# A change to a kernel

A Trainium2 kernel in raw Bass. Each change is traced through the code before it is run; then its result is given, and at the end why.

## The inputs

From the reference program:

~~~python
kernel_name = 'mk_lm_tower_d1_tok_ids512_r4_a945ba'
~~~

The reference program's inputs, by name, type and shape:

~~~text
x: int32 [16, 128]
mask_BS_f1_0: float32 [16, 128]
fside_BS_emb: float32 [16, 128]
L0_tok_pos: float32 [128, 128]
L0_tok_g1: float32 [128]
L0_tok_b1: float32 [128]
L0_tok_conv_w: float32 [3, 128, 256]
L0_tok_conv_b: float32 [256]
L0_tok_g2: float32 [128]
L0_tok_b2: float32 [128]
L0_attn_Wq: float32 [128, 128]
L0_attn_Wk: float32 [128, 128]
L0_attn_Wv: float32 [128, 128]
L0_ffn_Wr: float32 [128, 16]
L0_ffn_br: float32 [16]
L0_ffn_W1: float32 [16, 128, 256]
L0_ffn_b1: float32 [16, 256]
L0_ffn_W2: float32 [16, 256, 128]
L0_ffn_b2: float32 [16, 128]
~~~

## The kernel

This version passes the check below.

~~~python
from contextlib import ExitStack
import concourse.bass as bass
from concourse import mybir
F32 = mybir.dt.float32
BF16 = mybir.dt.bfloat16
I32 = mybir.dt.int32
U32 = mybir.dt.uint32
ALU = mybir.AluOpType
ACT = mybir.ActivationFunctionType
AX_X = mybir.AxisListType.X
P = 128
LN_EPS = 1e-5
Q_THRESH = K_THRESH = 0.25
V_THRESH = 0.3
MASK_THRESH = 0.1
TOPK_FLOOR = 1e-9
TOPK = 2
RSQRT_SEED = float(0x5F3759DF)
ROW = 132
ROW_PLACE = 128
def tower_kernel(nc, x, emb, pos, g1, b1, conv_w, conv_b, g2, b2, Wq, Wk, Wv, Wr, br, W1, fb1, W2, fb2, out):
    SEQS, L = x.shape
    ROWS_EMB, D = emb.shape
    TAPS = conv_w.shape[0]
    EXPERTS, _, HID = W1.shape
    assert L == P and D == P and HID == 2 * P
    T = SEQS * L
    GS = 4
    GROUPS = SEQS // GS
    N = GS * L
    PAD = TAPS - 1
    REGION = T + P
    DUMMY = EXPERTS * REGION
    SLOTS = DUMMY + P
    FULL = TOPK * T // P
    TILES = FULL + EXPERTS
    U = 16
    assert TILES % U == 0
    NOWHERE = 1 << 20
    slots = nc.dram_tensor("slots", [SLOTS, ROW], F32).ap()
    parts = nc.dram_tensor("parts", [TOPK * T, D], F32).ap()
    with ExitStack() as ctx:
        def sb(name, shape, dt=F32):
            return ctx.enter_context(nc.sbuf_tensor(name, shape, dt))
        def sem(name):
            return ctx.enter_context(nc.semaphore(name))
        bank = [ctx.enter_context(nc.psum_tensor(f"bank{i}", [P, 512], F32)) for i in range(8)]
        ids_i = sb("ids_i", [SEQS, L], I32)
        ids_f = sb("ids_f", [SEQS, 4, L])
        ids_b = sb("ids_b", [SEQS, L], BF16)
        emb_sb = sb("emb_sb", [ROWS_EMB, D])
        pos_sb = sb("pos_sb", [P, D])
        rows4 = sb("rows4", [4, P])
        cols4 = sb("cols4", [P, 4])
        convw_sb = sb("convw_sb", [P, TAPS, 2 * D])
        wqkv = sb("wqkv", [P, 3, D])
        wqkvT = sb("wqkvT", [P, 3, D])
        g2_bc = sb("g2_bc", [P, D])
        b2_bc = sb("b2_bc", [P, D])
        wr_sb = sb("wr_sb", [P, EXPERTS])
        br_row = sb("br_row", [1, EXPERTS])
        ones_row = sb("ones_row", [1, P])
        w1_sb = sb("w1_sb", [P, EXPERTS, HID])
        w2_sb = sb("w2_sb", [P, EXPERTS, 2, D])
        fb1_bc = sb("fb1_bc", [P, EXPERTS, HID])
        fb2_bc = sb("fb2_bc", [P, EXPERTS, D])
        ident = sb("ident", [P, P])
        ident_b = sb("ident_b", [P, P], BF16)
        ones_b = sb("ones_b", [P, P], BF16)
        before_b = sb("before_b", [P, P], BF16)
        causal = sb("causal", [P, P])
        part_id = sb("part_id", [P, 1])
        expert_id = sb("expert_id", [P, EXPERTS])
        region_at = sb("region_at", [P, EXPERTS])
        tile_id = sb("tile_id", [P, FULL])
        zero_rows = sb("zero_rows", [P, ROW])
        onehot = sb("onehot", [ROWS_EMB, GROUPS, N])
        work_a = sb("work_a", [P, GROUPS, N])
        work_b = sb("work_b", [P, GROUPS, N])
        work_c = sb("work_c", [P, GROUPS, N])
        work_d = sb("work_d", [P, GROUPS, N])
        x1T = sb("x1T", [P, GROUPS, GS, PAD + L])
        h0 = sb("h0", [P, GROUPS, N])
        h1 = sb("h1", [P, GROUPS, N])
        spike_q = sb("spike_q", [P, GROUPS, N], BF16)
        spike_k = sb("spike_k", [P, GROUPS, N], BF16)
        spike_v = sb("spike_v", [P, GROUPS, N], BF16)
        routed = sb("routed", [P, GROUPS, N], BF16)
        stage = sb("stage", [P, TOPK, GROUPS, GS, ROW])
        LNS = 4
        stats = sb("stats", [P, LNS, GROUPS, GS, 6])
        mean_var = sb("mean_var", [P, LNS * GROUPS, GS, 2])
        rs_work = sb("rs_work", [P, 10, LNS * GROUPS, GS])
        logits = sb("logits", [P, GROUPS * GS, EXPERTS])
        top8 = sb("top8", [P, GROUPS * GS, 8])
        top8_at = sb("top8_at", [P, GROUPS * GS, 8], U32)
        chosen = sb("chosen", [P, GROUPS, TOPK, GS * EXPERTS])
        chosen_b = sb("chosen_b", [P, GROUPS, GS * EXPERTS], BF16)
        group_sum = sb("group_sum", [P, GROUPS, EXPERTS])
        chosen_sum = sb("chosen_sum", [P, GROUPS + 1, EXPERTS], BF16)
        rank_of = sb("rank_of", [P, GROUPS, TOPK, GS * EXPERTS])
        slot_f = sb("slot_f", [P, GROUPS, TOPK * GS])
        slot_of = sb("slot_of", [P, GROUPS, TOPK, GS], I32)
        shifted = sb("shifted", [P, GROUPS * GS, EXPERTS])
        exps = sb("exps", [P, GROUPS * GS, EXPERTS])
        top_shifted = sb("top_shifted", [P, GROUPS * GS, TOPK])
        top_exps = sb("top_exps", [P, GROUPS * GS, TOPK])
        top_probs = sb("top_probs", [P, GROUPS * GS, TOPK])
        w_work = sb("w_work", [P, 5, GROUPS * GS])
        w_top = sb("w_top", [P, GROUPS * GS, TOPK])
        count_i = sb("count_i", [P, EXPERTS], I32)
        tiles_i = sb("tiles_i", [P, EXPERTS], I32)
        tiles_f = sb("tiles_f", [P, EXPERTS])
        zeros_e = sb("zeros_e", [P, EXPERTS])
        tiles_upto = sb("tiles_upto", [P, EXPERTS])
        skip_rows = sb("skip_rows", [P, EXPERTS])
        done_before = sb("done_before", [P, FULL, EXPERTS])
        skipped = sb("skipped", [P, FULL, EXPERTS])
        tile_expert = sb("tile_expert", [P, FULL])
        tile_w = sb("tile_w", [P, FULL], I32)
        tile_skip = sb("tile_skip", [P, FULL])
        tile_row_f = sb("tile_row_f", [P, FULL])
        tile_row = sb("tile_row", [P, FULL], I32)
        tail_row = sb("tail_row", [P, EXPERTS], I32)
        xt = sb("xt", [P, U, ROW])
        xtT = sb("xtT", [P, 2, P])
        hid = sb("hid", [P, 2, HID])
        act_h = sb("act_h", [P, 2, HID])
        act_hT = sb("act_hT", [P, 2, HID])
        y_sb = work_a[:].rearrange("p g (s d) -> p (g s) d", d=D)
        ids_in, emb_in, rows_in, conv_in, qkv_in = map(sem, ("ids_in", "emb_in", "rows_in", "conv_in", "qkv_in"))
        gb2_in, router_in, w1_in, w2_in, fb_in = map(sem, ("gb2_in", "router_in", "w1_in", "w2_in", "fb_in"))
        consts_ready = sem("consts_ready")
        pool_chain, dve_chain = sem("pool_chain"), sem("dve_chain")
        ids_ready, ids_spread, onehot_ready = map(sem, ("ids_ready", "ids_spread", "onehot_ready"))
        cols_psum, cols_ready, qkvT_psum, qkvT_ready = map(sem, ("cols_psum", "cols_ready", "qkvT_psum", "qkvT_ready"))
        x0_psum, x0_used = sem("x0_psum"), sem("x0_used")
        stats_ready = [sem(f"stats{i}_ready") for i in range(LNS)]
        ln_ready = [sem(f"ln{i}_ready") for i in range(LNS)]
        normed = [sem(f"normed{i}") for i in range(LNS)]
        xhatT_psum, x1T_ready, convg_psum, conva_psum = map(sem, ("xhatT_psum", "x1T_ready", "convg_psum", "conva_psum"))
        tanh_ready, a_ready, glu_ready, z_psum, scaled_ready, h0_ready = map(
            sem, ("tanh_ready", "a_ready", "glu_ready", "z_psum", "scaled_ready", "h0_ready"))
        xaT_psum, xaT_ready, qkv_psum, spikes_ready = map(sem, ("xaT_psum", "xaT_ready", "qkv_psum", "spikes_ready"))
        score_psum, routed_ready, attn_psum, h1_ready = map(sem, ("score_psum", "routed_ready", "attn_psum", "h1_ready"))
        xfT_psum, xfT_ready, logits_psum = map(sem, ("xfT_psum", "xfT_ready", "logits_psum"))
        logits_ready, shifted_ready, exp_ready, chosen_ready, rank_psum, slots_ready = map(
            sem, ("logits_ready", "shifted_ready", "exp_ready", "chosen_ready", "rank_psum", "slots_ready"))
        count_psum, count_ready, table_ready = map(sem, ("count_psum", "count_ready", "table_ready"))
        staged = sem("staged")
        rows_out, zeros_out, dummy_out = map(sem, ("rows_out", "zeros_out", "dummy_out"))
        xt_in = [sem(f"xt_in{i}") for i in range(U)]
        placed = [sem(f"placed{i}") for i in range(U)]
        t_xT_psum, t_xT, t_h_psum, t_h, t_act, t_actT_psum, t_actT, t_y_psum, t_y = map(
            sem, ("t_xT_psum", "t_xT", "t_h_psum", "t_h", "t_act", "t_actT_psum", "t_actT", "t_y_psum", "t_y"))
        parts_in = [sem(f"parts_in{g}") for g in range(GROUPS)]
        base_ready, stored = sem("base_ready"), sem("stored")
        scaled_y, y_out = [sem(f"scaled_y{g}") for g in range(GROUPS)], [sem(f"y_out{g}") for g in range(GROUPS)]
        def blocks(ap, s):
            return ap[:, s * P:(s + 1) * P]
        def by_seq(ap, n=P):
            return ap.rearrange("p (s n) -> p s n", n=n)
        EARLY = dict(x0=-2, weights=4, stats0=1, rsqrt0=3, ln0=5, xhatT=7, x1T=8, convg=9, conva=13, tanh=10, a=18)
        STAGES = dict(x1=13.5, glu=15, z=16, stats1=17, rsqrt1=17.1, ln1=19, scale=20, h0=20.5, stats2=21, rsqrt2=21.1, ln2=23, xaT=27, xaTout=27.2, qkv=28, spikes=29, score=31, mask=32, attn=33.5, h1out=33.7, stats3=34, rsqrt3=34.1, ln3=38, copy=43, xfT=38.5, xfTout=39, logits=39.5, logitsout=39.7, choose=41, rank=47, slot=49, scatter=53)
        EARLY_PERIOD, PERIOD = 13, 16
        def front(**program):
            order = [(start + EARLY_PERIOD * g, g, stage) for stage, start in EARLY.items() for g in range(GROUPS)]
            order += [(start + PERIOD * g, g, stage) for stage, start in STAGES.items() for g in range(GROUPS)]
            for _, g, stage in sorted(order):
                if stage in program:
                    program[stage](g)
        def norm_at(which, g):
            return slice(which * GROUPS + g, which * GROUPS + g + 1)
        def rsqrt(dve, link, at):
            v, y, y2, h, q, z, a, b = (rs_work[:, i, at, :] for i in range(8))
            link(dve.tensor_scalar(v, mean_var[:, at, :, 1], LN_EPS, None, ALU.add))
            link(dve.tensor_scalar(y.bitcast(I32), v.bitcast(I32), -0.5, RSQRT_SEED, ALU.mult, ALU.add))
            link(dve.tensor_tensor(y2, y, y, ALU.mult))
            link(dve.tensor_tensor(h, y2, v, ALU.mult))
            link(dve.scalar_tensor_tensor(out=q, in0=h, scalar=-10 / 3, in1=h, op0=ALU.add, op1=ALU.mult))
            link(dve.scalar_tensor_tensor(out=z, in0=q, scalar=5.0, in1=y, op0=ALU.add, op1=ALU.mult))
            link(dve.scalar_tensor_tensor(out=a, in0=z, scalar=-0.5 * 0.375 ** 3, in1=v, op0=ALU.mult, op1=ALU.mult))
            link(dve.tensor_tensor(b, a, z, ALU.mult))
            link(dve.scalar_tensor_tensor(out=rs_work[:, 8, at, :], in0=b, scalar=1.5 * 0.375, in1=z, op0=ALU.add,
                                          op1=ALU.mult))
            return dve.scalar_tensor_tensor(out=rs_work[:, 9, at, :], in0=mean_var[:, at, :, 0], scalar=-1.0,
                                            in1=rs_work[:, 8, at, :], op0=ALU.mult, op1=ALU.mult)
        def rsqrt_pool(pool, link, at):
            var, mean = mean_var[:, at, :, 1], mean_var[:, at, :, 0]
            v, y, y2, h, q, z, a, b, rstd, shift = (rs_work[:, i, at, :] for i in range(10))
            link(pool.tensor_scalar(v, var, LN_EPS, None, ALU.add))
            link(pool.tensor_scalar(y.bitcast(I32), v.bitcast(I32), -0.5, RSQRT_SEED, ALU.mult, ALU.add))
            link(pool.tensor_tensor(y2, y, y, ALU.mult))
            link(pool.tensor_tensor(h, y2, v, ALU.mult))
            link(pool.tensor_scalar(q, h, -10 / 3, None, ALU.add))
            link(pool.tensor_tensor(a, q, h, ALU.mult))
            link(pool.tensor_scalar(b, a, 5.0, None, ALU.add))
            link(pool.tensor_tensor(z, b, y, ALU.mult))
            link(pool.tensor_tensor(y2, z, z, ALU.mult))
            link(pool.tensor_tensor(h, y2, v, ALU.mult))
            link(pool.tensor_scalar(q, h, -0.5 * 0.375 ** 3, 1.5 * 0.375, ALU.mult, ALU.add))
            link(pool.tensor_tensor(rstd, q, z, ALU.mult))
            link(pool.tensor_tensor(a, mean, rstd, ALU.mult))
            return pool.tensor_scalar(shift, a, -1.0, None, ALU.mult)
        TILE_STEPS = dict(load_expert=0, turn_x=0, evacuate_x=0, first=1, add_b1=1, gelu=2, turn_act=3,
                          evacuate_act=3, second=4, add_b2=4)
        def experts(**program):
            for step in range(TILES + max(TILE_STEPS.values())):
                for name, run in program.items():
                    if 0 <= step - TILE_STEPS[name] < TILES:
                        run(step - TILE_STEPS[name])
        def experts_of(eng):
            of = {}
            def load_expert(j):
                if j < FULL:
                    e = eng.value_load(tile_w[0:1, j:j + 1], min_val=0, max_val=EXPERTS - 1)
                    of[j] = bass.ds(e, 1)
                else:
                    of[j] = slice(j - FULL, j - FULL + 1)
            return load_expert, of.__getitem__
        def flat(ap):
            return ap.rearrange("p o n -> p (o n)")
        work = dict(xhat=work_b, tanh=work_c, a=work_d, glu=work_a, zhat=work_b, scaled=work_c, xa=work_a, xaT=work_b, xfT=work_d)
        def zero_fill(eng, e):
            n = eng.value_load(count_i[0:1, e:e + 1], min_val=0, max_val=T)
            eng.dma_start(slots[bass.ds(n + e * REGION, P), :], zero_rows[:]).then_inc(zeros_out, 16)
        block = ctx.enter_context(nc.Block())
        @block.sync
        def _(sp):
            sp.dma_start(ids_i[:], x).then_inc(ids_in, 16)
            sp.dma_start(emb_sb[:], emb).then_inc(emb_in, 16)
            sp.dma_start(pos_sb[:], pos).then_inc(emb_in, 16)
            for i, row in enumerate((g1, b1, conv_b[0:D], conv_b[D:2 * D])):
                sp.dma_start(rows4[i:i + 1, :], row.rearrange("(o n) -> o n", o=1)).then_inc(rows_in, 16)
            sp.dma_start(convw_sb[:], conv_w.rearrange("w i o -> i w o")).then_inc(conv_in, 16)
            for i, w in enumerate((Wq, Wk, Wv)):
                sp.dma_start(wqkv[:, i, :], w).then_inc(qkv_in, 16)
            sp.dma_start(g2_bc[:], g2.partition_broadcast(P)).then_inc(gb2_in, 16)
            sp.dma_start(b2_bc[:], b2.partition_broadcast(P)).then_inc(gb2_in, 16)
            sp.dma_start(wr_sb[:], Wr).then_inc(router_in, 16)
            sp.dma_start(br_row[:], br.rearrange("(o n) -> o n", o=1)).then_inc(router_in, 16)
            sp.dma_start(w1_sb[:], W1.rearrange("e d h -> d e h")).then_inc(w1_in, 16)
            sp.dma_start(w2_sb[:], W2.rearrange("e (c p) d -> p e c d", p=P)).then_inc(w2_in, 16)
            sp.dma_start(fb1_bc[:].rearrange("p e h -> p (e h)"),
                         fb1.rearrange("e h -> (e h)").partition_broadcast(P)).then_inc(fb_in, 16)
            sp.dma_start(fb2_bc[:].rearrange("p e d -> p (e d)"),
                         fb2.rearrange("e d -> (e d)").partition_broadcast(P)).then_inc(fb_in, 16)
            sp.wait_ge(consts_ready, 2)
            sp.dma_start(slots[DUMMY:DUMMY + P, :], zero_rows[:]).then_inc(dummy_out, 16)
            sp.wait_ge(count_ready, 1)
            for e in range(EXPERTS // 2):
                zero_fill(sp, e)
            sp.wait_ge(table_ready, 1)
            sp.wait_ge(dummy_out, 16)
            sp.wait_ge(rows_out, 16 * TOPK * SEQS)
            for j in range(TILES):
                u = j % U
                if j < FULL:
                    row = sp.value_load(tile_row[0:1, j:j + 1], min_val=0, max_val=DUMMY)
                else:
                    row = sp.value_load(tail_row[0:1, j - FULL:j - FULL + 1], min_val=0, max_val=DUMMY - P)
                if j == FULL:
                    sp.wait_ge(zeros_out, 16 * EXPERTS)
                if j >= U:
                    sp.wait_ge(placed[u], 16 * (j // U))
                sp.dma_start(xt[:, u, :], slots[bass.ds(row, P), :]).then_inc(xt_in[u], 16)
            for u in range(U):
                sp.wait_ge(placed[u], 16 * (TILES // U))
            both = parts.rearrange("(k b p) d -> k p b d", k=TOPK, p=P)
            for g in range(GROUPS):
                for k, buf in enumerate((work_a, work_b)):
                    sp.dma_start(by_seq(buf[:, g, :]), both[k, :, g * GS:(g + 1) * GS, :]).then_inc(parts_in[g], 16)
            tokens = out.rearrange("b t d -> t b d")
            for g in range(GROUPS):
                sp.wait_ge(y_out[g], 1)
                sp.dma_start(tokens[:, g * GS:(g + 1) * GS, :],
                             by_seq((work_c, work_b)[g % 2][:, g, :])).then_inc(stored, 16)
            sp.wait_ge(stored, 16 * GROUPS)
        @block.gpsimd
        def _(pool):
            done = [0]
            def link(ins):
                done[0] += 1
                ins.then_inc(pool_chain, 1)
                pool.wait_ge(pool_chain, done[0])
            link(pool.memset(ident[:], 0.0))
            pool.iota(part_id[:], pattern=[[0, 1]], base=0, channel_multiplier=1, allow_small_or_imprecise_dtypes=True)
            link(pool.affine_select(out=ident[:], in_=ident[:], compare_op=ALU.not_equal, fill=1.0, base=0,
                                    pattern=[[-1, P]], channel_multiplier=1))
            pool.tensor_copy(ident_b[:], ident[:]).then_inc(consts_ready, 1)
            pool.memset(x1T[:, :, :, 0:PAD], 0.0)
            pool.memset(ones_b[:], 1.0)
            pool.memset(ones_row[:], 1.0)
            pool.memset(zero_rows[:], 0.0)
            pool.memset(zeros_e[:], 0.0)
            pool.memset(causal[:], 1.0)
            pool.memset(stage[:, :, :, :, D:], 0.0)
            link(pool.memset(chosen_sum[:, 0, :], 0.0))
            pool.affine_select(out=causal[:], in_=causal[:], compare_op=ALU.is_ge, fill=0.0, base=0,
                               pattern=[[1, P]], channel_multiplier=-1)
            pool.affine_select(out=before_b[:], in_=ones_b[:], compare_op=ALU.is_gt, fill=0.0, base=0,
                               pattern=[[1, P]], channel_multiplier=-1)
            pool.iota(expert_id[:], pattern=[[1, EXPERTS]], base=0, channel_multiplier=0,
                      allow_small_or_imprecise_dtypes=True)
            pool.iota(region_at[:], pattern=[[REGION, EXPERTS]], base=0, channel_multiplier=0,
                      allow_small_or_imprecise_dtypes=True)
            pool.iota(tile_id[:], pattern=[[1, FULL]], base=0, channel_multiplier=0,
                      allow_small_or_imprecise_dtypes=True)
            for k in range(TOPK):
                pool.iota(stage[:, k, :, :, ROW_PLACE:ROW_PLACE + 1].bitcast(I32), pattern=[[N, GROUPS], [P, GS], [0, 1]],
                          base=k * T, channel_multiplier=1)
            pool.memset(zero_rows[:, ROW_PLACE:ROW_PLACE + 1].bitcast(I32), NOWHERE).then_inc(consts_ready, 1)
            pool.wait_ge(consts_ready, 2)
            def rsqrt_x0(g):
                if g >= 1:
                    pool.wait_ge(stats_ready[0], g + 1)
                    rsqrt_pool(pool, link, norm_at(0, g)).then_inc(ln_ready[0], 1)
            def scale_g2(g):
                if g == 0:
                    pool.wait_ge(gb2_in, 32)
                pool.wait_ge(normed[1], g + 1)
                pool.tensor_tensor(by_seq(work["scaled"][:, g, :]), by_seq(work["zhat"][:, g, :]),
                                   g2_bc[:].unsqueeze(1).broadcast_to([P, GS, D]), ALU.mult).then_inc(scaled_ready, 1)
            def scatter_rows(g):
                pool.wait_ge(staged, g + 1)
                pool.wait_ge(slots_ready, g + 1)
                for s in range(GS):
                    for k in range(TOPK):
                        pool.indirect_dma_start(
                            out=slots, out_offset=bass.IndirectOffsetOnAxis(
                                ap=slot_of[:, g, k, s:s + 1].bitcast(U32), axis=0),
                            in_=stage[:, k, g, s, :], in_offset=None).then_inc(rows_out, 16)
            front(rsqrt0=rsqrt_x0, scale=scale_g2, scatter=scatter_rows)
            last_place = pool.to_reg(TOPK * T - 1)
            for j in range(TILES):
                u = j % U
                pool.wait_ge(t_y, j + 1)
                pool.indirect_dma_start(
                    out=parts, out_offset=bass.IndirectOffsetOnAxis(ap=xt[:, u, ROW_PLACE:ROW_PLACE + 1].bitcast(U32), axis=0),
                    in_=y_sb[:, u, :], in_offset=None, bounds_check=last_place,
                    oob_is_err=False).then_inc(placed[u], 16)
            pool.wait_ge(base_ready, 1)
            for g in range(1, GROUPS, 2):
                pool.wait_ge(scaled_y[g], 1)
                link(pool.tensor_tensor(work_a[:, g, :], work_d[:, g, :], h0[:, g, :], ALU.add))
                pool.tensor_tensor(work_b[:, g, :], work_a[:, g, :], work_c[:, g, :], ALU.add).then_inc(y_out[g], 1)
        @block.scalar
        def _(act):
            def weights(g):
                if g == 0:
                    act.wait_ge(cols_psum, 1)
                    act.activation(cols4[:, 0:2], bank[7][:, 0:2], ACT.Copy)
                    act.activation(cols4[:, 2:4], bank[7][:, 2:4], ACT.Copy, scale=0.5).then_inc(cols_ready, 1)
                    act.wait_ge(qkvT_psum, 1)
                    act.activation(wqkvT[:].rearrange("p w n -> p (w n)"), bank[6][:, 0:3 * D],
                                   ACT.Copy).then_inc(qkvT_ready, 1)
                    act.wait_ge(cols_ready, 1)
            def normalise(g, which, src, dst):
                act.wait_ge(ln_ready[which], g + 1)
                at = which * GROUPS + g
                for s in range(GS):
                    last = act.activation(dst[s], src[s], ACT.Identity, scale=rs_work[:, 8, at, s:s + 1],
                                          bias=rs_work[:, 9, at, s:s + 1])
                last.then_inc(normed[which], 1)
            def parts_of(buf, g):
                return [blocks(buf[:, g, :], s) for s in range(GS)]
            def norm_x0(g):
                normalise(g, 0, [blocks(bank[0], s) for s in range(GS)], parts_of(work["xhat"], g))
            def evacuate_x1T(g):
                act.wait_ge(xhatT_psum, g + 1)
                act.activation(x1T[:, g, :, PAD:], by_seq(bank[0][:]), ACT.Identity, scale=cols4[:, 0:1],
                               bias=cols4[:, 1:2]).then_inc(x1T_ready, 1)
            def gate_tanh(g):
                act.wait_ge(convg_psum, g + 1)
                act.activation(work["tanh"][:, g, :], bank[2][:], ACT.Tanh, scale=0.5,
                               bias=cols4[:, 3:4]).then_inc(tanh_ready, 1)
            def gate_a(g):
                act.wait_ge(conva_psum, g + 1)
                act.activation(work["a"][:, g, :], bank[3][:], ACT.Identity, scale=0.5,
                               bias=cols4[:, 2:3]).then_inc(a_ready, 1)
            def norm_z(g):
                normalise(g, 1, [blocks(bank[1], s) for s in range(GS)], parts_of(work["zhat"], g))
            def norm_h0(g):
                normalise(g, 2, parts_of(h0, g), parts_of(work["xa"], g))
            def evacuate_xaT(g):
                act.wait_ge(xaT_psum, g + 1)
                act.activation(work["xaT"][:, g, :], bank[1][:], ACT.Copy).then_inc(xaT_ready, 1)
            def evacuate_h1(g):
                act.wait_ge(attn_psum, g + 1)
                act.activation(h1[:, g, :], bank[4][:], ACT.Copy).then_inc(h1_ready, 1)
            def norm_h1(g):
                normalise(g, 3, parts_of(h1, g), [stage[:, 0, g, s, 0:D] for s in range(GS)])
            def copy_rows(g):
                act.wait_ge(normed[3], g + 1)
                act.activation(stage[:, 1, g, :, 0:D], stage[:, 0, g, :, 0:D], ACT.Copy).then_inc(staged, 1)
            def evacuate_xfT(g):
                act.wait_ge(xfT_psum, g + 1)
                act.activation(work["xfT"][:, g, :], bank[6][:], ACT.Copy).then_inc(xfT_ready, 1)
            def copy_logits(g):
                act.wait_ge(logits_psum, g + 1)
                act.activation(logits[:, g * GS:(g + 1) * GS, :].rearrange("p s e -> p (s e)"),
                               bank[7][:, 0:GS * EXPERTS], ACT.Copy).then_inc(logits_ready, 1)
            front(weights=weights, ln0=norm_x0, x1T=evacuate_x1T, tanh=gate_tanh, a=gate_a, logitsout=copy_logits, ln1=norm_z, ln2=norm_h0, xaTout=evacuate_xaT, h1out=evacuate_h1, ln3=norm_h1,
                  copy=copy_rows, xfTout=evacuate_xfT)
            act.wait_ge(shifted_ready, 1)
            act.activation(exps[:], shifted[:], ACT.Exp)
            act.activation(top_exps[:], top_shifted[:], ACT.Exp).then_inc(exp_ready, 1)
            act.wait_ge(count_ready, 1)
            for e in range(EXPERTS // 2, EXPERTS):
                zero_fill(act, e)
            def evacuate_x(j):
                b = j % 2
                act.wait_ge(t_xT_psum, j + 1)
                act.activation(xtT[:, b, :], bank[b][:, 0:P], ACT.Copy).then_inc(t_xT, 1)
            def gelu(j):
                b = j % 2
                act.wait_ge(t_h, j + 1)
                act.activation(act_h[:, b, :], hid[:, b, :], ACT.Gelu).then_inc(t_act, 1)
            def evacuate_act(j):
                b = j % 2
                act.wait_ge(t_actT_psum, j + 1)
                act.activation(act_hT[:, b, :], bank[4 + b][:, 0:HID], ACT.Copy).then_inc(t_actT, 1)
            experts(evacuate_x=evacuate_x, evacuate_act=evacuate_act, gelu=gelu)
            act.wait_ge(base_ready, 1)
            for g in range(1, GROUPS, 2):
                act.wait_ge(parts_in[g], 32)
                for s in range(GS):
                    act.activation(blocks(work_d[:, g, :], s), blocks(work_a[:, g, :], s), ACT.Identity,
                                   scale=w_top[:, g * GS + s, 0:1])
                    last = act.activation(blocks(work_c[:, g, :], s), blocks(work_b[:, g, :], s), ACT.Identity,
                                          scale=w_top[:, g * GS + s, 1:2])
                last.then_inc(scaled_y[g], 1)
        @block.vector
        def _(dve):
            done = [0]
            def link(ins):
                done[0] += 1
                ins.then_inc(dve_chain, 1)
                dve.wait_ge(dve_chain, done[0])
            dve.wait_ge(ids_in, 16)
            link(dve.tensor_scalar(ids_f[:, 0, :], ids_i[:], 0.0, float(ROWS_EMB), ALU.is_lt, ALU.mult))
            link(dve.tensor_tensor(ids_f[:, 1, :], ids_f[:, 0, :], ids_i[:], ALU.add))
            dve.tensor_scalar(ids_b[:], ids_f[:, 1, :], 0.0, float(ROWS_EMB - 1), ALU.max,
                              ALU.min).then_inc(ids_ready, 1)
            dve.wait_ge(consts_ready, 1)
            for g in range(GROUPS):
                dve.wait_ge(ids_spread, g + 1)
                dve.tensor_scalar(onehot[:, g, :], bank[2 + g][0:ROWS_EMB, :], part_id[0:ROWS_EMB, :], None,
                                  ALU.is_equal).then_inc(onehot_ready, 1)
            def layer_stats(g, which, src):
                for s in range(GS):
                    last = dve.bn_stats(stats[:, which, g, s, :], blocks(src, s))
                link(last)
                for s in range(GS):
                    last = dve.bn_aggr(mean_var[:, which * GROUPS + g, s, :], stats[:, which, g, s, :])
                last.then_inc(stats_ready[which], 1)
            def scale_and_shift(which, g):
                dve.wait_ge(stats_ready[which], g + 1)
                rsqrt(dve, link, norm_at(which, g)).then_inc(ln_ready[which], 1)
            def stats_x0(g):
                if g == 1:
                    dve.wait_ge(consts_ready, 2)
                dve.wait_ge(x0_psum, g + 1)
                layer_stats(g, 0, bank[0])
            def rsqrt_x0(g):
                if g == 0:
                    scale_and_shift(0, g)
            def glu(g):
                dve.wait_ge(tanh_ready, g + 1)
                dve.wait_ge(a_ready, g + 1)
                dve.scalar_tensor_tensor(out=work["glu"][:, g, :], in0=work["tanh"][:, g, :], scalar=1.0,
                                         in1=work["a"][:, g, :], op0=ALU.add, op1=ALU.mult).then_inc(glu_ready, 1)
            def stats_z(g):
                dve.wait_ge(z_psum, g + 1)
                layer_stats(g, 1, bank[1])
            def rsqrt_z(g):
                scale_and_shift(1, g)
            def make_h0(g):
                dve.wait_ge(scaled_ready, g + 1)
                dve.tensor_tensor(by_seq(h0[:, g, :]), by_seq(work["scaled"][:, g, :]),
                                  b2_bc[:].unsqueeze(1).broadcast_to([P, GS, D]), ALU.add).then_inc(h0_ready, 1)
            def stats_h0(g):
                dve.wait_ge(h0_ready, g + 1)
                layer_stats(g, 2, h0[:, g, :])
            def rsqrt_h0(g):
                scale_and_shift(2, g)
            def spikes(g):
                dve.wait_ge(qkv_psum, g + 1)
                dve.tensor_scalar(spike_q[:, g, :], bank[4][:], Q_THRESH, None, ALU.is_ge)
                dve.tensor_scalar(spike_k[:, g, :], bank[5][:], K_THRESH, None, ALU.is_ge)
                dve.tensor_scalar(spike_v[:, g, :], bank[6][:], V_THRESH, None, ALU.is_ge).then_inc(spikes_ready, 1)
            def route_mask(g):
                dve.wait_ge(score_psum, g + 1)
                dve.scalar_tensor_tensor(out=by_seq(routed[:, g, :]), in0=by_seq(bank[5][:]), scalar=MASK_THRESH,
                                         in1=causal[:].unsqueeze(1).broadcast_to([P, GS, P]), op0=ALU.is_gt,
                                         op1=ALU.mult).then_inc(routed_ready, 1)
            def stats_h1(g):
                dve.wait_ge(h1_ready, g + 1)
                layer_stats(g, 3, h1[:, g, :])
            def rsqrt_h1(g):
                scale_and_shift(3, g)
            def by_expert(ap):
                return ap.rearrange("p (s e) -> p s e", e=EXPERTS)
            def choose(g):
                dve.wait_ge(logits_ready, g + 1)
                seqs = slice(g * GS, (g + 1) * GS)
                for s in range(g * GS, (g + 1) * GS):
                    last = dve.max(top8[:, s, :], logits[:, s, :])
                link(last)
                for s in range(g * GS, (g + 1) * GS):
                    last = dve.max_index(top8_at[:, s, :], top8[:, s, :], logits[:, s, :])
                link(last)
                both = [P, TOPK, GS, EXPERTS]
                link(dve.tensor_tensor(chosen[:, g, :, :].rearrange("p k (s e) -> p k s e", e=EXPERTS),
                                       expert_id[:].unsqueeze(1).unsqueeze(1).broadcast_to(both),
                                       top8_at[:, seqs, 0:TOPK].rearrange("p s k -> p k s").unsqueeze(3)
                                       .broadcast_to(both), ALU.is_equal))
                dve.tensor_tensor(chosen_b[:, g, :], chosen[:, g, 0, :], chosen[:, g, 1, :],
                                  ALU.add).then_inc(chosen_ready, 1)
                dve.wait_ge(chosen_ready, 2 * g + 1)
                counts = chosen_b[:, g, :].rearrange("p (s e) -> p e s", e=EXPERTS)
                link(dve.tensor_reduce(group_sum[:, g, :], counts, AX_X, ALU.add))
                dve.tensor_tensor(chosen_sum[:, g + 1, :], group_sum[:, g, :], chosen_sum[:, g, :],
                                  ALU.add).then_inc(chosen_ready, 1)
            def slots_of(g):
                dve.wait_ge(rank_psum, g + 1)
                link(dve.tensor_tensor(rank_of[:, g, :, :], chosen[:, g, :, :],
                                       bank[7][:, 64:64 + GS * EXPERTS].unsqueeze(1)
                                       .broadcast_to([P, TOPK, GS * EXPERTS]), ALU.mult))
                link(dve.tensor_reduce(slot_f[:, g, :], rank_of[:, g, :, :].rearrange("p k (s e) -> p (k s) e", e=EXPERTS),
                                       AX_X, ALU.add))
                dve.tensor_copy(slot_of[:, g, :, :].rearrange("p k s -> p (k s)"),
                                slot_f[:, g, :]).then_inc(slots_ready, 1)
            front(stats0=stats_x0, rsqrt0=rsqrt_x0, glu=glu, stats1=stats_z, rsqrt1=rsqrt_z, h0=make_h0,
                  stats2=stats_h0, rsqrt2=rsqrt_h0, spikes=spikes, mask=route_mask, stats3=stats_h1, rsqrt3=rsqrt_h1, choose=choose, slot=slots_of)
            dve.wait_ge(count_psum, 1)
            dve.tensor_copy(count_i[:], bank[7][:, 128:128 + EXPERTS]).then_inc(count_ready, 1)
            dve.wait_ge(count_ready, 1)
            link(dve.tensor_scalar(tiles_i[:], count_i[:], P.bit_length() - 1, None, ALU.logical_shift_right))
            link(dve.tensor_copy(tiles_f[:], tiles_i[:]))
            dve.tensor_scalar(skip_rows[:], tiles_f[:], -float(P), float(REGION), ALU.mult, ALU.add)
            dve.scalar_tensor_tensor(out=tail_row[:], in0=tiles_f[:], scalar=float(P), in1=region_at[:], op0=ALU.mult,
                                     op1=ALU.add)
            link(dve.tensor_tensor_scan(tiles_upto[:], tiles_f[:], zeros_e[:], 0.0, ALU.add, ALU.add))
            every = [P, FULL, EXPERTS]
            link(dve.tensor_tensor(done_before[:], tile_id[:].unsqueeze(2).broadcast_to(every),
                                   tiles_upto[:].unsqueeze(1).broadcast_to(every), ALU.is_ge))
            dve.tensor_tensor(skipped[:], done_before[:], skip_rows[:].unsqueeze(1).broadcast_to(every), ALU.mult)
            link(dve.tensor_reduce(tile_expert[:], done_before[:], AX_X, ALU.add))
            link(dve.tensor_reduce(tile_skip[:], skipped[:], AX_X, ALU.add))
            dve.tensor_scalar(tile_w[:], tile_expert[:], float(EXPERTS - 1), None, ALU.min)
            link(dve.scalar_tensor_tensor(out=tile_row_f[:], in0=tile_id[:], scalar=float(P), in1=tile_skip[:],
                                          op0=ALU.mult, op1=ALU.add))
            dve.tensor_scalar(tile_row[:], tile_row_f[:], float(DUMMY), None, ALU.min).then_inc(table_ready, 1)
            largest = top8[:, :, 0:1]
            dve.tensor_tensor(shifted[:], logits[:], largest.broadcast_to([P, GROUPS * GS, EXPERTS]), ALU.subtract)
            dve.tensor_tensor(top_shifted[:], top8[:, :, 0:TOPK], largest.broadcast_to([P, GROUPS * GS, TOPK]),
                              ALU.subtract).then_inc(shifted_ready, 1)
            dve.wait_ge(h1_ready, GROUPS)
            for g in range(GROUPS):
                last = dve.tensor_tensor(by_seq(h0[:, g, :]), by_seq(h1[:, g, :]), stage[:, 0, g, :, 0:D], ALU.add)
            link(last)
            dve.wait_ge(exp_ready, 1)
            link(dve.tensor_reduce(w_work[:, 0, :], exps[:], AX_X, ALU.add))
            link(dve.reciprocal(w_work[:, 1, :], w_work[:, 0, :]))
            link(dve.tensor_tensor(top_probs[:], top_exps[:],
                                   w_work[:, 1, :].unsqueeze(2).broadcast_to([P, GROUPS * GS, TOPK]), ALU.mult))
            link(dve.tensor_tensor(w_work[:, 2, :], top_probs[:, :, 0], top_probs[:, :, 1], ALU.add))
            link(dve.tensor_scalar(w_work[:, 3, :], w_work[:, 2, :], TOPK_FLOOR, None, ALU.max))
            link(dve.reciprocal(w_work[:, 4, :], w_work[:, 3, :]))
            dve.tensor_tensor(w_top[:], top_probs[:],
                                   w_work[:, 4, :].unsqueeze(2).broadcast_to([P, GROUPS * GS, TOPK]),
                                   ALU.mult).then_inc(base_ready, 1)
            dve.wait_ge(table_ready, 1)
            dve.wait_ge(fb_in, 32)
            load_expert, expert_of = experts_of(dve)
            def add_b1(j):
                b = j % 2
                dve.wait_ge(t_h_psum, j + 1)
                dve.tensor_tensor(hid[:, b, :], bank[2 + b][:, 0:HID], flat(fb1_bc[:, expert_of(j), :]),
                                  ALU.add).then_inc(t_h, 1)
            def add_b2(j):
                u, b = j % U, j % 2
                dve.wait_ge(t_y_psum, j + 1)
                dve.tensor_tensor(y_sb[:, u, :], bank[6 + b][:, 0:D], flat(fb2_bc[:, expert_of(j), :]),
                                  ALU.add).then_inc(t_y, 1)
            experts(load_expert=load_expert, add_b2=add_b2, add_b1=add_b1)
            dve.wait_ge(base_ready, 1)
            for g in range(0, GROUPS, 2):
                dve.wait_ge(parts_in[g], 32)
                for s in range(GS):
                    last = dve.scalar_tensor_tensor(
                        out=blocks(work_d[:, g, :], s), in0=blocks(work_a[:, g, :], s), scalar=w_top[:, g * GS + s, 0:1],
                        in1=blocks(h0[:, g, :], s), op0=ALU.mult, op1=ALU.add)
                link(last)
                for s in range(GS):
                    last = dve.scalar_tensor_tensor(
                        out=blocks(work_c[:, g, :], s), in0=blocks(work_b[:, g, :], s), scalar=w_top[:, g * GS + s, 1:2],
                        in1=blocks(work_d[:, g, :], s), op0=ALU.mult, op1=ALU.add)
                last.then_inc(y_out[g], 1)
        @block.tensor
        def _(pe):
            pe.wait_ge(consts_ready, 1)
            pe.wait_ge(ids_ready, 1)
            for g in range(GROUPS):
                for s in range(GS):
                    b = g * GS + s
                    last = pe.matmul(blocks(bank[2 + g][0:ROWS_EMB, :], s),
                                     ident_b[0:SEQS, b:b + 1].broadcast_to([SEQS, ROWS_EMB]), ids_b[:],
                                     start=True, stop=True)
                last.then_inc(ids_spread, 1)
            def weights(g):
                if g == 0:
                    pe.wait_ge(onehot_ready, GROUPS)
                    pe.wait_ge(rows_in, 64)
                    pe.transpose(bank[7][:, 0:4], rows4[:], ident[0:4, 0:4]).then_inc(cols_psum, 1)
                    pe.wait_ge(qkv_in, 48)
                    for i in range(3):
                        last = pe.transpose(bank[6][:, i * D:(i + 1) * D], wqkv[:, i, :], ident[:])
                    last.then_inc(qkvT_psum, 1)
                    pe.wait_ge(consts_ready, 2)
            def turn(dst, src):
                for s in range(GS):
                    last = pe.transpose(blocks(dst, s), src[s], ident[:])
                return last
            def parts_of(buf, g):
                return [blocks(buf[:, g, :], s) for s in range(GS)]
            def lookup(g):
                if g == 0:
                    pe.wait_ge(emb_in, 32)
                if g >= 1:
                    pe.wait_ge(x1T_ready, g)
                pe.matmul(by_seq(bank[0][:]), ident[:], pos_sb[:].unsqueeze(1).broadcast_to([P, GS, D]),
                          start=True, stop=False)
                pe.wait_ge(onehot_ready, g + 1)
                for s in range(GS):
                    last = pe.matmul(blocks(bank[0], s), blocks(onehot[:, g, :], s), emb_sb[:], start=False,
                                     stop=(s == GS - 1))
                last.then_inc(x0_psum, 1)
            def turn_xhat(g):
                pe.wait_ge(normed[0], g + 1)
                turn(bank[0], parts_of(work["xhat"], g)).then_inc(xhatT_psum, 1)
            def conv(half, g, free, full):
                if g == 0:
                    pe.wait_ge(conv_in, 16)
                pe.wait_ge(x1T_ready, g + 1)
                if g >= 1:
                    pe.wait_ge(free, g)
                acc = bank[3 - half]
                for w in range(TAPS):
                    last = pe.matmul(by_seq(acc[:]), convw_sb[:, w, half * D:(half + 1) * D],
                                     x1T[:, g, :, w:w + L], start=(w == 0), stop=(w == TAPS - 1))
                last.then_inc(full, 1)
            def conv_gate(g):
                conv(1, g, tanh_ready, convg_psum)
            def conv_a(g):
                conv(0, g, a_ready, conva_psum)
            def add_x1(g):
                pe.wait_ge(x1T_ready, g + 1)
                if g >= 1:
                    pe.wait_ge(xaT_ready, g)
                for s in range(GS):
                    pe.matmul(blocks(bank[1], s), x1T[:, g, s, PAD:], ident[:], start=(s == 0), stop=False)
            def add_glu(g):
                pe.wait_ge(glu_ready, g + 1)
                for s in range(GS):
                    last = pe.matmul(blocks(bank[1], s), blocks(work["glu"][:, g, :], s), ident[:], start=False,
                                     stop=(s == GS - 1))
                last.then_inc(z_psum, 1)
            def turn_xa(g):
                pe.wait_ge(normed[2], g + 1)
                turn(bank[1], parts_of(work["xa"], g)).then_inc(xaT_psum, 1)
            def project(g):
                if g == 0:
                    pe.wait_ge(qkvT_ready, 1)
                pe.wait_ge(xaT_ready, g + 1)
                if g >= 1:
                    pe.wait_ge(h1_ready, g)
                    pe.wait_ge(xfT_ready, g)
                xaT = work["xaT"][:, g, :]
                pe.matmul(bank[4][:], wqkvT[:, 0, :], xaT, start=True, stop=True)
                pe.matmul(bank[5][:], wqkvT[:, 1, :], xaT, start=True, stop=True)
                for s in range(GS):
                    last = pe.matmul(blocks(bank[6], s), blocks(xaT, s), wqkvT[:, 2, :], start=True, stop=True)
                last.then_inc(qkv_psum, 1)
            def score(g):
                pe.wait_ge(spikes_ready, g + 1)
                for s in range(GS):
                    last = pe.matmul(blocks(bank[5], s), blocks(spike_k[:, g, :], s), blocks(spike_q[:, g, :], s),
                                     start=True, stop=True)
                last.then_inc(score_psum, 1)
                pe.matmul(bank[4][:], ident[:], h0[:, g, :], start=True, stop=False)
            def attend(g):
                pe.wait_ge(routed_ready, g + 1)
                for s in range(GS):
                    last = pe.matmul(blocks(bank[4], s), blocks(routed[:, g, :], s), blocks(spike_v[:, g, :], s),
                                     start=False, stop=(s == GS - 1))
                last.then_inc(attn_psum, 1)
            def turn_xf(g):
                pe.wait_ge(normed[3], g + 1)
                turn(bank[6], [stage[:, 0, g, s, 0:D] for s in range(GS)]).then_inc(xfT_psum, 1)
            def router(g):
                if g == 0:
                    pe.wait_ge(router_in, 32)
                pe.wait_ge(xfT_ready, g + 1)
                if g >= 1:
                    pe.wait_ge(slots_ready, g)
                pe.matmul(bank[7][:, 0:GS * EXPERTS].rearrange("p (s e) -> p s e", e=EXPERTS), ones_row[:],
                          br_row[:].unsqueeze(1).broadcast_to([1, GS, EXPERTS]), start=True, stop=False)
                for s in range(GS):
                    last = pe.matmul(bank[7][:, s * EXPERTS:(s + 1) * EXPERTS], blocks(work["xfT"][:, g, :], s),
                                     wr_sb[:], start=False, stop=(s == GS - 1))
                last.then_inc(logits_psum, 1)
            def rank(g):
                pe.wait_ge(chosen_ready, 2 * g + 1)
                ranks = bank[7][:, 64:64 + GS * EXPERTS]
                pe.matmul(ranks.rearrange("p (s e) -> p s e", e=EXPERTS), ones_row[:],
                          region_at[0:1, :].unsqueeze(1).broadcast_to([1, GS, EXPERTS]), start=True, stop=False)
                pe.matmul(ranks, before_b[:], chosen_b[:, g, :], start=False, stop=False)
                for s in range(GS - 1):
                    behind = GS - 1 - s
                    pe.matmul(ranks[:, (s + 1) * EXPERTS:].rearrange("p (s e) -> p s e", e=EXPERTS), ones_b[:],
                              chosen_b[:, g, s * EXPERTS:(s + 1) * EXPERTS].unsqueeze(1)
                              .broadcast_to([P, behind, EXPERTS]), start=False, stop=False)
                pe.matmul(ranks.rearrange("p (s e) -> p s e", e=EXPERTS), ones_b[:],
                          chosen_sum[:, g, :].unsqueeze(1).broadcast_to([P, GS, EXPERTS]),
                          start=False, stop=True).then_inc(rank_psum, 1)
                if g == GROUPS - 1:
                    pe.wait_ge(slots_ready, GROUPS)
                    pe.matmul(bank[7][:, 128:128 + EXPERTS], ones_b[:], chosen_sum[:, GROUPS, :],
                              start=True, stop=True).then_inc(count_psum, 1)
            front(weights=weights, x0=lookup, xhatT=turn_xhat, convg=conv_gate, conva=conv_a, x1=add_x1, z=add_glu, xaT=turn_xa, qkv=project, score=score, attn=attend,
                  xfT=turn_xf, logits=router, rank=rank)
            pe.wait_ge(table_ready, 1)
            pe.wait_ge(w1_in, 16)
            pe.wait_ge(w2_in, 16)
            load_expert, expert_of = experts_of(pe)
            def turn_x(j):
                u, b = j % U, j % 2
                pe.wait_ge(xt_in[u], 16 * (j // U + 1))
                pe.transpose(bank[b][:, 0:P], xt[:, u, 0:D], ident[:]).then_inc(t_xT_psum, 1)
            def first(j):
                b = j % 2
                pe.wait_ge(t_xT, j + 1)
                pe.matmul(bank[2 + b][:, 0:HID], xtT[:, b, :], flat(w1_sb[:, expert_of(j), :]),
                          start=True, stop=True).then_inc(t_h_psum, 1)
            def turn_act(j):
                b = j % 2
                pe.wait_ge(t_act, j + 1)
                for c in range(2):
                    last = pe.transpose(bank[4 + b][:, c * P:(c + 1) * P], act_h[:, b, c * P:(c + 1) * P], ident[:])
                last.then_inc(t_actT_psum, 1)
            def second(j):
                b = j % 2
                pe.wait_ge(t_actT, j + 1)
                if j == TILES - 1:
                    pe.wait_ge(t_y, j - 1)
                for c in range(2):
                    last = pe.matmul(bank[6 + b][:, 0:D], act_hT[:, b, c * P:(c + 1) * P],
                                     flat(w2_sb[:, expert_of(j), c, :]), start=(c == 0), stop=(c == 1))
                last.then_inc(t_y_psum, 1)
            experts(load_expert=load_expert, turn_x=turn_x, turn_act=turn_act, second=second, first=first)
_INS = ["x", "fside_BS_emb", "L0_tok_pos", "L0_tok_g1", "L0_tok_b1", "L0_tok_conv_w", "L0_tok_conv_b", "L0_tok_g2",
        "L0_tok_b2", "L0_attn_Wq", "L0_attn_Wk", "L0_attn_Wv", "L0_ffn_Wr", "L0_ffn_br", "L0_ffn_W1", "L0_ffn_b1",
        "L0_ffn_W2", "L0_ffn_b2"]
def kernel(**inputs):
    import numpy as _np
    import concourse.bacc as _bacc
    from concourse import mybir as _mybir
    from concourse.bass_utils import run_bass_kernel_spmd as _run
    nc = _bacc.Bacc("TRN2", target_bir_lowering=False, num_devices=1)
    arrays, args = {}, []
    for name in _INS:
        a = _np.ascontiguousarray(inputs[name])
        arrays[f"in_{name}_dram"] = a
        args.append(nc.dram_tensor(f"in_{name}_dram", a.shape, _mybir.dt.from_np(a.dtype), kind="ExternalInput").ap())
    args.append(nc.dram_tensor("out_0_dram", (16, 128, 128), _mybir.dt.float32, kind="ExternalOutput").ap())
    tower_kernel(nc, *args)
    r = _run(nc, [arrays], core_ids=[0])
    return r.results[0]["out_0_dram"]
~~~

## The check

Each version is built for the chip and then run in the instruction-level simulator with its race detector on. The run must end, and the outputs must be finite and agree with the reference within bounds. A version can fail by a data race, a semaphore race, a deadlock, NaN or inf, wrong values, a read of memory that it has not written, or a refusal by the build. The simulator fills memory that was never written with NaN and refuses most reads of bytes that still belong to an earlier tile. The race detector takes semaphore waits and drains, with what follows from them, as order. Queue order serves between TensorE's matmuls and transposes, except in the row-tile case below; on another engine it does not order a compute instruction's write after an earlier compute instruction's read, whatever the distance. It also counts as data races, when nothing orders them, two engines on one PSUM bank and 32-partition quadrant, reads included; two matmuls from different row tiles of one tiling mode into one bank and quadrant; and two Pool instructions in which different Q7 cores both read or both write the same 16 partitions, the cores being counted from each operand's start partition. A wait on an engine's compute instruction covers its earlier compute instructions. Most reads of SBUF or PSUM bytes last written under another tensor's name are refused, padding included.

## Change 1, to the kernel above

~~~diff
--- before.py
+++ after.py
@@ -162,7 +162,7 @@
             return ap.rearrange("p (s n) -> p s n", n=n)
         EARLY = dict(x0=-2, weights=4, stats0=1, rsqrt0=3, ln0=5, xhatT=7, x1T=8, convg=9, conva=13, tanh=10, a=18)
         STAGES = dict(x1=13.5, glu=15, z=16, stats1=17, rsqrt1=17.1, ln1=19, scale=20, h0=20.5, stats2=21, rsqrt2=21.1, ln2=23, xaT=27, xaTout=27.2, qkv=28, spikes=29, score=31, mask=32, attn=33.5, h1out=33.7, stats3=34, rsqrt3=34.1, ln3=38, copy=43, xfT=38.5, xfTout=39, logits=39.5, logitsout=39.7, choose=41, rank=47, slot=49, scatter=53)
-        EARLY_PERIOD, PERIOD = 13, 16
+        EARLY_PERIOD, PERIOD = 6, 16
         def front(**program):
             order = [(start + EARLY_PERIOD * g, g, stage) for stage, start in EARLY.items() for g in range(GROUPS)]
             order += [(start + PERIOD * g, g, stage) for stage, start in STAGES.items() for g in range(GROUPS)]
@@ -384,7 +384,7 @@
                 normalise(g, 2, parts_of(h0, g), parts_of(work["xa"], g))
             def evacuate_xaT(g):
                 act.wait_ge(xaT_psum, g + 1)
-                act.activation(work["xaT"][:, g, :], bank[1][:], ACT.Copy).then_inc(xaT_ready, 1)
+                act.activation(work["xaT"][:, g, :], bank[0][:], ACT.Copy).then_inc(xaT_ready, 1)
             def evacuate_h1(g):
                 act.wait_ge(attn_psum, g + 1)
                 act.activation(h1[:, g, :], bank[4][:], ACT.Copy).then_inc(h1_ready, 1)
@@ -395,7 +395,7 @@
                 act.activation(stage[:, 1, g, :, 0:D], stage[:, 0, g, :, 0:D], ACT.Copy).then_inc(staged, 1)
             def evacuate_xfT(g):
                 act.wait_ge(xfT_psum, g + 1)
-                act.activation(work["xfT"][:, g, :], bank[6][:], ACT.Copy).then_inc(xfT_ready, 1)
+                act.activation(work["xfT"][:, g, :], bank[3][:], ACT.Copy).then_inc(xfT_ready, 1)
             def copy_logits(g):
                 act.wait_ge(logits_psum, g + 1)
                 act.activation(logits[:, g * GS:(g + 1) * GS, :].rearrange("p s e -> p (s e)"),
@@ -658,7 +658,7 @@
             def add_x1(g):
                 pe.wait_ge(x1T_ready, g + 1)
                 if g >= 1:
-                    pe.wait_ge(xaT_ready, g)
+                    pe.wait_ge(normed[1], g)
                 for s in range(GS):
                     pe.matmul(blocks(bank[1], s), x1T[:, g, s, PAD:], ident[:], start=(s == 0), stop=False)
             def add_glu(g):
@@ -669,14 +669,17 @@
                 last.then_inc(z_psum, 1)
             def turn_xa(g):
                 pe.wait_ge(normed[2], g + 1)
-                turn(bank[1], parts_of(work["xa"], g)).then_inc(xaT_psum, 1)
+                if g == 0:
+                    pe.wait_ge(x1T_ready, GROUPS)
+                else:
+                    pe.wait_ge(xaT_ready, g)
+                turn(bank[0], parts_of(work["xa"], g)).then_inc(xaT_psum, 1)
             def project(g):
                 if g == 0:
                     pe.wait_ge(qkvT_ready, 1)
                 pe.wait_ge(xaT_ready, g + 1)
                 if g >= 1:
                     pe.wait_ge(h1_ready, g)
-                    pe.wait_ge(xfT_ready, g)
                 xaT = work["xaT"][:, g, :]
                 pe.matmul(bank[4][:], wqkvT[:, 0, :], xaT, start=True, stop=True)
                 pe.matmul(bank[5][:], wqkvT[:, 1, :], xaT, start=True, stop=True)
@@ -698,7 +701,11 @@
                 last.then_inc(attn_psum, 1)
             def turn_xf(g):
                 pe.wait_ge(normed[3], g + 1)
-                turn(bank[6], [stage[:, 0, g, s, 0:D] for s in range(GS)]).then_inc(xfT_psum, 1)
+                if g == 0:
+                    pe.wait_ge(a_ready, GROUPS)
+                else:
+                    pe.wait_ge(xfT_ready, g)
+                turn(bank[3], [stage[:, 0, g, s, 0:D] for s in range(GS)]).then_inc(xfT_psum, 1)
             def router(g):
                 if g == 0:
                     pe.wait_ge(router_in, 32)
~~~

### Trace

1. The hunks in order.
   - `EARLY_PERIOD` goes from 13 to 6, which moves the g >= 1 copies of x0, stats0, rsqrt0, ln0, xhatT, x1T, convg, tanh, conva and a in every engine's program.
   - `evacuate_xaT` reads bank[0] instead of bank[1].
   - `evacuate_xfT` reads bank[3] instead of bank[6].
   - `add_x1` waits on `normed[1]` instead of `xaT_ready`.
   - `turn_xa` writes bank[0], with a new wait on `x1T_ready` (g = 0) or `xaT_ready`.
   - `project` loses its `xfT_ready` wait.
   - `turn_xf` writes bank[3], with a new wait on `a_ready` (g = 0) or `xfT_ready`.

2. The period. `front` sorts tuples (start + period * g, g, stage), and each engine emits its own stages in that order. With SEQS = 16 and GS = 4, GROUPS is 4. The early times become:
   - x0: -2, 4, 10, 16
   - weights: 4 (only g = 0 acts)
   - stats0: 1, 7, 13, 19
   - rsqrt0: 3, 9, 15, 21
   - ln0: 5, 11, 17, 23
   - xhatT: 7, 13, 19, 25
   - x1T: 8, 14, 20, 26
   - convg: 9, 15, 21, 27
   - tanh: 10, 16, 22, 28
   - conva: 13, 19, 25, 31
   - a: 18, 24, 30, 36

3. TensorE's program from the start: x0(0) at -2, weights(0) at 4 (the tuple with g = 0 sorts before g = 1), x0(1) at 4, xhatT(0) at 7, convg(0) at 9, x0(2) at 10. Under the old period x0(1) stood at 11, after xhatT(0) at 7 and x1T(0) at 8. Now x0(1) stands before xhatT(0). Does any wait in x0(1) need xhatT(0)?

4. `lookup` is not touched by the diff. It contains `if g >= 1: pe.wait_ge(x1T_ready, g)`, so x0(1) waits for `x1T_ready` >= 1. The only increment is in `evacuate_x1T`, `.then_inc(x1T_ready, 1)`, on ScalarE. Its first trip begins with `act.wait_ge(xhatT_psum, g + 1)`, that is, >= 1. The only increment of `xhatT_psum` is in `turn_xhat`: `turn(bank[0], ...).then_inc(xhatT_psum, 1)`, on TensorE at time 7, behind x0(1) in the same instruction stream.

5. Could TensorE reach xhatT(0) past the blocked wait? The wait is an instruction in the engine's own stream. The Trainium skill gives TensorE only the pulling ahead of weight loads past matmuls in flight; matmuls stay in program order, and a transpose is a matmul. So turn_xhat(0) never issues. The cycle is x0(1) -> `x1T_ready` 1 -> x1T(0) -> `xhatT_psum` 1 -> xhatT(0) -> behind x0(1).

6. Does everything before the cycle run? x0(0) skips the `x1T_ready` wait and needs `emb_in` 32 and `onehot_ready` 1. weights(0) needs `onehot_ready` 4, `rows_in` 64, `qkv_in` 48 and `consts_ready` 2, all supplied by the sync, Pool and DVE preambles. DVE does stats0(0) and rsqrt0(0), giving `ln_ready[0]` = 1. ScalarE does weights(0) at 4, then norm_x0(0) at 5, giving `normed[0]` = 1, then stops in evacuate_x1T(0). DVE next meets stats0(1) at 7, waiting for `x0_psum` 2, which x0(1) would give. Pool stops in rsqrt_x0(1), waiting for `stats_ready[0]` 2. Sync waits on `count_ready`. All five engines stand still, whatever the timing.

7. Could a race appear in that prefix? Bank 0 is written by x0(0), read by DVE after `x0_psum`, and read by ScalarE after `ln_ready[0]`. Banks 6 and 7 are written in weights(0) after `onehot_ready` 4 and read after `qkvT_psum` and `cols_psum`. Banks 2 to 5 carry the spread ids and are last read before `onehot_ready` 4. The prefix uses the same waits as before the change, and no moved bank is touched in it.

8. Bank 0 for xaT, had the program gone on. `turn_xa(0)` waits `x1T_ready` 4, after the last ScalarE read of bank 0 by evacuate_x1T(3). The time is 26 against 27 for xaT(0), so this wait alone makes no cycle. Later trips wait `xaT_ready` g, which covers the previous read. That use is ordered.

9. Bank 3 for xfT. `turn_xf(0)` waits `a_ready` 4. gate_a(3) is at 36 and conva(3) at 31, both before xfT(0) at 38.5. Later trips wait `xfT_ready` g. Bank 3 is ordered too.

10. Bank 1 in `add_x1`. Its readers are now `stats_z` on DVE and `norm_z` on ScalarE. `normed[1]` >= g follows norm_z(g - 1), which waited `ln_ready[1]`, which came after the statistics. Both reads are covered. norm_z(0) at 19 precedes x1(1) at 29.5.

11. Bank 6 in `project` without `xfT_ready`. The remaining reader is `spikes` on DVE. The kept wait `h1_ready` >= g follows attn(g - 1), which waited `routed_ready`, and route_mask(g - 1) comes after spikes(g - 1) on DVE; a wait on an engine's compute instruction covers its earlier compute instructions. The removed wait is not missed. The initial weight transpose in bank 6 is covered by `qkvT_ready`.

12. Operands: transposes into banks 0 and 3 are fp32 [128, 128] blocks in one 2 KiB bank, and the ScalarE reads are [128, 512]. No SBUF growth and no new name.

13. Weighing. The bank moves of steps 8 to 11 look consistent. The shortened period, however, puts x0(1) ahead of xhatT(0) while `lookup` still waits for the previous group's `x1T_ready`. That cycle is certain on every schedule and comes before any moved bank is used. The forecast is a deadlock, with TensorE in x0(1) and ScalarE in x1T(0).

Verdict before the run: it deadlocks (chance of passing: 2 in 100).

### Result

The version deadlocked.

~~~text
DeadlockException: Deadlock detected!
simulate(): machine quiescent with 69 timeline(s) still parked — deadlock:
  core 0 I-1287: parked on SemWait { wait: SyncWait { sync_type: semaphore, id: 134, ant_name: Some("xhatT_psum"), wait_mode: sem_ge_imm, wait_value: Some(1), wait_reg: None }, receive_overhead_ns: 8 }
  core 0 I-1913: parked on SemWait { wait: SyncWait { sync_type: semaphore, id: 120, ant_name: Some("x0_psum"), wait_mode: sem_ge_imm, wait_value: Some(2), wait_reg: None }, receive_overhead_ns: 7 }
[cut]
~~~

## Trying a fix

Steps 3 to 5 found this: I-1287 waits `xhatT_psum` 1, `evacuate_x1T(0)`; I-1913 waits `x0_psum` 2, `stats_x0(1)`. Keeping `EARLY_PERIOD` 6 needs x0 through x1T within six units; moving x0, stats0, rsqrt0 and ln0 later supplies it.

~~~diff
--- before.py
+++ after.py
@@ -161,5 +161,5 @@
         def by_seq(ap, n=P):
             return ap.rearrange("p (s n) -> p s n", n=n)
-        EARLY = dict(x0=-2, weights=4, stats0=1, rsqrt0=3, ln0=5, xhatT=7, x1T=8, convg=9, conva=13, tanh=10, a=18)
+        EARLY = dict(x0=2.2, weights=4, stats0=3, rsqrt0=5, ln0=6, xhatT=7, x1T=8, convg=9, conva=13, tanh=10, a=18)
         STAGES = dict(x1=13.5, glu=15, z=16, stats1=17, rsqrt1=17.1, ln1=19, scale=20, h0=20.5, stats2=21, rsqrt2=21.1, ln2=23, xaT=27, xaTout=27.2, qkv=28, spikes=29, score=31, mask=32, attn=33.5, h1out=33.7, stats3=34, rsqrt3=34.1, ln3=38, copy=43, xfT=38.5, xfTout=39, logits=39.5, logitsout=39.7, choose=41, rank=47, slot=49, scatter=53)
         EARLY_PERIOD, PERIOD = 6, 16
~~~

x0 now stands at 2.2, 8.2, 14.2 and 20.2, each later one after the previous x1T at 8, 14 and 20. The new risk is DVE at glu(0), 15, waiting for a(0), 18, ahead of stats0(2); the tie at 18 puts a(0) before ln0(2), so this closes no cycle. The moved banks keep their waits, and work buffers stay per group. A pass is likely, with some risk from an overlooked order. Chance of passing: 90 in 100.

The patched version passed the check.

The pass confirms that the new order closes the deadlock and that the moved banks pass in the simulator; the patched version was not run on a chip. It cures the fault, keeping `EARLY_PERIOD` 6, both bank moves and every wait. "needs x0 through x1T within six units" is too strong: each engine sorts only its own stages, so TensorE needs x0(1) after xhatT(0), an x0 of 1 or more (at 1 the two tie at 7, and the tuple with g = 0 sorts first). Moving x0 alone is another place to try, not run.

## Why change 1 failed

The deciding rule is in the code, helped by a skill page: each engine issues its stages in sorted order, TensorE's matmuls keep program order and only weight loads are pulled ahead. Before the change x0(1) stood at -2 + 13 = 11, behind xhatT(0) at 7, so the wait in `lookup` was safe. A chip would hang too (not run).

The trace in hindsight. The forecast was right, and for the real cause. Steps 3 to 5 decided it, and they hold; steps 4 and 6 together named in advance both waits that the message prints (the try credits steps 3 to 5, but the `x0_psum` 2 wait is found in step 6). One phrase is too wide: step 7 says that no moved bank is touched in the prefix, but by its own account x0(0) writes bank 0, the spread ids use bank 3 and weights(0) uses bank 6; only the moved uses are absent from it. Step 13 repeats the phrase when it puts the cycle before any moved bank is used. The failing run never reached the moved uses of steps 8 to 11; the patched version keeps them and passed, which closes them for the simulator only.

To carry over. When a stage period is shortened in such a sorted schedule, recompute for each engine where the stages of the later groups land, and check that no wait in them depends, through the other engines, on work issued later on its own stream.
